# A change to a kernel

A Trainium2 kernel in raw Bass. Each change is traced through the code before it is run; then its result is given, and at the end why.

## The inputs

The reference program's inputs, by name, type and shape:

~~~text
x: float32 [12500, 16]
src: int32 [412500]
dst: int32 [412500]
edge_attr_16: float32 [412500, 16]
edge_type_8: int32 [412500]
edge_type_90: int32 [412500]
L0_gnn_Ws: float32 [16, 16]
L0_gnn_Wa: float32 [1, 48]
L0_gnn_weight: float32 [30, 16, 16]
L0_gnn_w_comp: float32 [90, 30]
L1_gnn_edge_emb: float32 [8, 256]
L1_gnn_w_ih: float32 [48, 16]
L1_gnn_w_hh: float32 [48, 16]
L1_gnn_b_ih: float32 [48]
L1_gnn_b_hh: float32 [48]
~~~

## The kernel

This version passes the check below. Parts that the changes do not touch are left out, as marked.

~~~python
import concourse.bass as bass
from concourse import mybir
from contextlib import ExitStack
from types import SimpleNamespace
F32 = mybir.dt.float32
I32 = mybir.dt.int32
BF16 = mybir.dt.bfloat16
F16 = mybir.dt.float16
ALU = mybir.AluOpType
ACT = mybir.ActivationFunctionType
AX = mybir.AxisListType.X
P = 128
D = 16
EPS = 1e-5
def build(nc, x, src, dst, edge_attr, type_8, type_90, Ws, Wa, weight, w_comp,
          edge_emb, w_ih, w_hh, b_ih, b_hh, out):
    NODES, EDGES = x.shape[0], src.shape[0]
    RELS, BASES = w_comp.shape
    TYPES = edge_emb.shape[0]
    CHUNK = 60
    CHUNKS = -(-EDGES // (P * CHUNK))
    CHUNKS += CHUNKS % 2
    COLS = CHUNKS * CHUNK
    LAST = EDGES - (P - 1) * COLS
    FULL = LAST // CHUNK // 2 * 2
    ROWS = P * COLS
    TILES = -(-NODES // P)
    TAIL = NODES - (TILES - 1) * P
    GROUP = 7
    GROUPS = TILES // GROUP
    REST = 112
    RD = D + 1
    RW = RELS * RD
    BANKS = 3
    BW = RW // BANKS
    HOT = 12
    HOTS = CHUNK // HOT
    assert TILES % GROUP == 0 and GROUPS % 2 == 0 and CHUNK % HOT == 0 and HOT % 2 == 0 and RW % BANKS == 0 and BW <= 512
    assert 0 < LAST <= COLS and TILES <= P
    PAIRS = CHUNKS // 2
    SUM_BANKS = 7
    SUM_TILES = TILES // SUM_BANKS
    assert TILES % SUM_BANKS == 0 and SUM_TILES * 2 * D <= 512 and TILES * 2 * D <= COLS
    BLOCKS = 8
# ... lines 45 to 54 stand in the diff
    ctx = ExitStack()
    with ctx:
        def sb(name, shape, dt=F32):
            return ctx.enter_context(nc.sbuf_tensor(name, shape, dt))
# ... lines 59 to 63 left out
            return [sem(f"{name}_{h}") for h in range(2)]
        relation_dram = nc.dram_tensor("relation_mats", (D * RELS, D), F32).ap()
        table0 = nc.dram_tensor("relation_table", (TILES * P * RELS, RD), F32).ap()
        table1 = nc.dram_tensor("type_table", (TILES * P * TYPES, D), F32).ap()
# ... lines 68 to 74 stand in the diff
        src_sb = sb("src_sb", [P, COLS + 2 * CHUNK], I32)
        t90_sb = sb("t90_sb", [P, COLS + 2 * CHUNK], I32)
        t8_sb = sb("t8_sb", [P, COLS + 2 * CHUNK], I32)
        dst_sb = sb("dst_sb", [P, COLS + 1], I32)
        dst_before = sb("dst_before", [P, 1], I32)
        whole = sb("whole", [P, COLS])
        ident = sb("ident", [P, P])
        ident_bf = sb("ident_bf", [P, P], BF16)
        ones = sb("ones", [P, P])
        earlier = sb("earlier", [P, P])
        iota_i = sb("iota_i", [P, P], I32)
        run_start = sb("run_start", [P, 1], I32)
# ... lines 87 to 89 left out
        wcT = sb("wcT", [BASES, RELS])
        basis = sb("basis", [BASES, D * D])
        mats = sb("mats", [RELS, D * D])
        Ws_sb = sb("Ws_sb", [D, D])
        WaT = sb("WaT", [D, 3])
        WaB = sb("WaB", [D, 3, P])
        rel_stack = sb("rel_stack", [P, RW], BF16)
# ... lines 97 to 112 stand in the diff
        source = sb("source", [P, DUO, D])
        by_in = sb("by_in", [P, DUO, RD, D])
        dst_w = sb("dst_w", [P, D])
        dst_score = sb("dst_score", [P, TILES])
        type_w = sb("type_w", [D, TYPES, D])
# ... lines 118 to 120 left out
        idx = sb("idx", [P, 2, CHUNK], I32)
        he = sb("he", [P, 2, CHUNK, D])
        rows0 = sb("rows0", [P, 2, CHUNK, RD])
        rel_w = rows0[0:D, :, :, :].rearrange("p h c f -> p (h c f)")[:, 0:RW].rearrange("p (r f) -> p r f", f=RD)
        rows1 = rows0[:, :, :, 0:D]
        he_dot = sb("he_dot", [P, CHUNK, D])
        score = sb("score", [P, CHUNK])
        weighted = he_dot
        cont = sb("cont", [P, CHUNK])
# ... lines 130 to 143 left out
        node_id = sb("node_id", [P, TILES], I32)
# ... lines 145 to 168 left out
        ps_table = [ps(f"ps_table_{h}", [P, BANKS, 512]) for h in range(2)]
# ... lines 170 to 175 left out
        weights_in, x_in, edges_in, late_in = sem("weights_in"), sem("x_in"), sem("edges_in"), sem("late_in")
# ... lines 177 to 185 left out
        idx0_set, rows0_in, rows0_used = sems("idx0_set"), sems("rows0_in"), sems("rows0_used")
# ... lines 187 to 199 left out
        idx1_set, rows1_in, cont_set = sems("idx1_set"), sems("rows1_in"), sem("cont_set")
# ... lines 201 to 204 left out
        product_mats_set, node_parts_set = sems("product_mats_set"), sem("node_parts_set")
        match_step = sems("match_step")
        keys_set, match_ps, match_sb, match_set = sems("keys_set"), sems("match_ps"), sems("match_sb"), sems("match_set")
        products_ps, products_used, rows_made = sems("products_ps"), sems("products_used"), sems("rows_made")
# ... lines 209 to 212 left out
        def wait_past(eng, signal, value):
            if not (isinstance(value, int) and value <= 0):
                eng.wait_ge(signal, value)
# ... lines 216 to 227 left out
        table0_v = table0.rearrange("(t p r) f -> p t (r f)", p=P, r=RELS)
        table1_v = table1.rearrange("(t p r) f -> p t (r f)", p=P, r=TYPES)
# ... lines 230 to 232 left out
        score_ps = ps_table[1][:, 0, :]
        match_bank = ps_misc[:, :].bitcast(F16).rearrange("p (k e) -> p k e", k=2)
        sum_banks = [ps_table[h][:, b, :] for h in range(2) for b in range(BANKS)] + [ps_misc[:, :]]
        def out_of_order(eng):
# ... lines 237 to 248 stand in the diff
            with nc.allow_non_contiguous_dma(reason="small weights, transposed once"):
                sp.wait_ge(pads_set, 1)
                sp.dma_start(wcT[:, :], w_comp.rearrange("r b -> b r")).then_inc(weights_in, 16)
# ... lines 252 to 260 left out
                sp.dma_start(relation_dram.rearrange("(i r) o -> r i o", r=RELS),
                             mats[:, :].rearrange("r (i o) -> r i o", o=D)).then_inc(mats_out, 16)
# ... lines 263 to 266 left out
                for k, part in enumerate(RIGHT_PARTS):
                    sp.dma_start(rel_stack[k * D:(k + 1) * D, :], rel_parts[:, part, :]).then_inc(stack_in, 16)
                for a, to, at in ((src, src_sb, 0), (type_90, t90_sb, 0), (dst, dst_sb, 1), (type_8, t8_sb, 0)):
                    body, last = edge_views(a)
                    sp.dma_start(to[0:REST, at:at + COLS], body[0:REST, :]).then_inc(edges_in, 16)
# ... lines 272 to 278 stand in the diff
                                 ).then_inc(late_in, 16)
                    sp.dma_start(gate_w[row:row + D, own:own + D], w[2 * D:3 * D, :].rearrange("g i -> i g")
                                 ).then_inc(late_in, 16)
                for b, row, own in ((b_ih, 2 * D, 2 * D), (b_hh, 2 * D + 1, 3 * D)):
                    b = b.rearrange("(a g) -> a g", a=1)
                    sp.dma_start(gate_w[row:row + 1, 0:2 * D], b[:, 0:2 * D]).then_inc(late_in, 16)
                    sp.dma_start(gate_w[row:row + 1, own:own + D], b[:, 2 * D:3 * D]).then_inc(late_in, 16)
                sp.dma_start(scan0[ROWS:ROWS + 1, :], zero_row[:, :]).then_inc(late_in, 16)
                sp.dma_start(scan1[ROWS:ROWS + 1, :], zero_row[:, 0:D]).then_inc(late_in, 16)
            def pair(i):
                for h in range(2):
                    sp.wait_ge(t0_dve[h], i + 1)
                    sp.wait_ge(t0_act[h], i + 1)
                    sp.dma_start(table0_v[:, bass.ds(i * 2 + h, 1), :], t0_buf[:, h:h + 1, :]).then_inc(t0_out[h], 16)
# ... lines 293 to 306 left out
            for n in range(FULL, CHUNKS):
# ... lines 308 to 311 left out
                at = min(n * CHUNK, LAST - left)
                sp.dma_start(he[P - 1:P, h, 0:left, :], he_last[:, at:at + left, :]).then_inc(he_in[h], 16)
            def sum_edges(layer, scan, width):
                rows = scan[0:ROWS, :].rearrange("(p c) f -> p c f", c=COLS)
                def load(c):
                    wait_past(sp, spread_set, c + layer * COLS)
                    sp.dma_start(edge_row[:, 0:width].unsqueeze(1), rows[:, bass.ds(c, 1), :]).then_inc(edge_in, 16)
# ... lines 319 to 328 left out
            def pair(i):
                for h in range(2):
                    sp.wait_ge(t1_sb, i * 2 + h + 1)
                    sp.dma_start(table1_v[:, tiles(i * 2 + h), :],
                                 t1_buf[:, h, :].rearrange("p (t f) -> p t f", t=GROUP)).then_inc(t1_out[h], 16)
# ... lines 334 to 347 left out
            sp.dma_start(out_v[:, TILES - GROUP:TILES - 1, :], out_buf[:, 1, 0:GROUP - 1, :]).then_inc(out_out[1], 16)
            sp.dma_start(out[(TILES - 1) * P:NODES, :], out_buf[0:TAIL, 1, GROUP - 1, :]).then_inc(out_out[1], 16)
# ... lines 350 to 352 left out
        def _(pool):
            pool.memset(ident[:, :], 0.0)
            pool.memset(earlier[:, :], 1.0).then_inc(consts_set, 1)
            pool.wait_ge(consts_set, 1)
            pool.affine_select(out=ident[:, :], in_=ident[:, :], compare_op=ALU.not_equal, fill=1.0, base=0,
# ... lines 358 to 364 stand in the diff
            pool.iota(iota_i[:, :], pattern=[[1, P]], base=0, channel_multiplier=0).then_inc(consts_set, 1)
            def stack_tile(t, h):
                for part in range(3):
                    at, count = LEFT_PARTS.index(part), LEFT_PARTS.count(part)
                    last = pool.tensor_copy(x_tile[:, h, at:at + count, :],
                                            node_parts[:, part, bass.ds(t, 1), :].to_broadcast([P, count, D]))
# ... lines 371 to 381 left out
            def gather(rows, table, index, width, landed):
                pool.sem_inc(gather_begun, 1)
                for k in range(width):
                    pool.indirect_dma_start(out=rows[:, k, :], out_offset=None, in_=table,
                                            in_offset=bass.IndirectOffsetOnAxis(ap=index[:, k:k + 1], axis=0)
                                            ).then_inc(landed, 16)
            def add_carries(layer, scan, scan_out, width):
# ... lines 389 to 391 left out
                pool.indirect_dma_start(out=scan, out_offset=bass.IndirectOffsetOnAxis(ap=fix_row[:, 0:1], axis=0),
                                        in_=carry[:, 0:width], in_offset=None, compute_op=ALU.add
# ... lines 394 to 396 left out
            def pair(i):
                for h in range(2):
                    pool.wait_ge(idx0_set[h], i + 1)
# ... lines 400 to 406 stand in the diff
            add_carries(0, scan0, scan0_out, 2 * D)
            pool.wait_ge(late_in, LATE_IN)
            def pair(i):
                for h in range(2):
# ... lines 411 to 413 left out
                    gather(sums0[:, h, :, :], scan0, group_row[:, h, :], GROUP, sums0_in[h])
# ... lines 415 to 417 left out
            def pair(i):
                for h in range(2):
                    pool.wait_ge(idx1_set[h], i + 1)
# ... lines 421 to 427 stand in the diff
            add_carries(1, scan1, scan1_out, D)
            def pair(i):
                for h in range(2):
# ... lines 431 to 433 left out
                    gather(sums1[:, h, :, :], scan1, group_row[:, h, :], GROUP, sums1_in[h])
# ... lines 435 to 438 left out
        def _(pe):
            pe.wait_ge(weights_in, WEIGHTS_IN)
            pe.matmul(ps_misc[0:RELS, 0:D * D], wcT[:, :], basis[:, :], start=True, stop=True).then_inc(mats_ps, 1)
# ... lines 442 to 478 left out
            def count_edges(i, q):
                pe.wait_ge(hot_set[q % 2], i * HOTS + q // 2 + 1)
# ... lines 481 to 485 left out
            def spread_quad(lay, m, quad, q):
                pe.wait_ge(keys_set[lay.n], m + 1)
                wait_past(pe, match_sb[lay.n], quad)
                for k in range(2):
                    for c in range(QUAD):
                        at = q * QUAD + c
                        last = pe.transpose(match_bank[:, k, c * P:(c + 1) * P],
                                            match_cols[:, k, at:at + 1].to_broadcast([P, P]), ident_f16[:, :])
                last.then_inc(match_ps[lay.n], 1)
            def products(lay, quad, b, duo):
                pe.wait_ge(match_set[lay.n], quad + 1)
                wait_past(pe, products_used[lay.n], quad * 2 + (duo - 1))
                if isinstance(quad, int) and quad == 0:
                    pe.wait_ge(product_mats_set[lay.n], 1)
# ... lines 500 to 523 stand in the diff
            def pair(i, last=False):
                for h in range(2):
                    def counts(q):
                        for k in COUNT_WITH[q]:
                            count_edges(i, h * HOTS + k)
                    if last and h == 1:
                        for k in range(HOTS):
                            count_edges(i, h * HOTS + k)
                    else:
                        chunk_by_products(layers[0], i * 2 + (h + 1), (h + 1) % 2, last, counts)
# ... lines 534 to 539 left out
            def carries(layer, width):
                pe.wait_ge(carry_step, 1 + 3 * layer)
                pe.transpose(ps_misc[0:width, 0:P], last_state[:, 0:width], ident[:, :]).then_inc(ends_ps, 1)
                pe.wait_ge(carry_step, 3 + 3 * layer)
                pe.transpose(ps_misc[:, P:P + width], carryT[0:width, :], ident[0:width, 0:width]).then_inc(carry_ps, 1)
# ... lines 545 to 570 left out
            pe.wait_ge(late_in, LATE_IN)
# ... lines 572 to 610 left out
        def _(act):
            act.wait_ge(xT_ps, 1)
            act.copy(xT[:, 0, :], xT_bank[0]).then_inc(xT_sb, 1)
            def pair(i):
                for h in range(2):
                    act.wait_ge(xT_ps, i * 2 + h + 2)
                    act.copy(xT[:, 1 - h, :], xT_bank[1 - h]).then_inc(xT_sb, 1)
                    act.wait_ge(t0_ps, i * 2 + h + 1)
                    wait_past(act, t0_out[h], i * 16)
                    act.copy(t0_buf[:, h, 2 * BW:RW], ps_table[h][:, 2, 0:BW]).then_inc(t0_act[h], 1)
# ... lines 621 to 644 stand in the diff
                pair(PAIRS - 1, True)
            chunks_out(layers[0], scan0_v, scan0_set, scan0_out)
            def pair(i):
                for h in range(2):
# ... lines 649 to 651 left out
                    act.copy(state[:, tiles(i * 2 + h), :], cat[:, h, :, D:2 * D]).then_inc(state_set, 1)
                    act.wait_ge(yT_ps, i * 2 + h + 1)
                    act.copy(catT[0:D, 0:4 * P], ps_misc[0:D, :])
                    act.copy(catT[0:D, 4 * P:GROUP * P], ps_hist[0:D, 0:(GROUP - 4) * P]).then_inc(yT_sb, 1)
                    act.wait_ge(t1_ps, i * 2 + h + 1)
                    wait_past(act, t1_out[h], i * 16)
                    act.copy(t1_buf[:, h, 0:4 * P], ps_table[h][:, 0, :])
                    act.copy(t1_buf[:, h, 4 * P:GROUP * P], ps_table[h][:, 1, 0:(GROUP - 4) * P]).then_inc(t1_sb, 1)
# ... lines 660 to 663 left out
            def pair(i):
                for h in range(2):
                    act.wait_ge(mT_ps, i * 2 + h + 1)
                    act.copy(catT[0:2 * D, 0:4 * P], ps_misc[0:2 * D, :])
                    act.copy(catT[0:2 * D, 4 * P:GROUP * P], ps_hist[0:2 * D, 0:(GROUP - 4) * P]).then_inc(mT_sb, 1)
# ... lines 669 to 678 left out
        def _(dve):
            prep_n = [0]
            def step(ins):
                prep_n[0] += 1
# ... lines 683 to 689 stand in the diff
            dve.memset(dst_sb[96:P, 1 + LAST:1 + COLS], NODES)
            dve.memset(dst_sb[:, 0:1], -1)
            dve.memset(dst_before[:, :], -1)
            dve.memset(gate_w[:, :], 0.0)
            dve.memset(zero_row[:, :], 0.0)
            dve.memset(zeros_bf[:, :], 0.0)
            dve.memset(ones[:, :], 1.0)
            dve.memset(catT[2 * D:2 * D + 2, :], 1.0)
            dve.memset(scanned[:, 1, :, :], 0.0)
            dve.memset(node_row[:, TILES:TILES + 2 * GROUP], 0)
            dve.memset(pass_on[:, 0:1], 0.0)
            dve.memset(endsT[:, :], 0.0).then_inc(pads_set, 1)
            def split(value, rest, parts):
                step(dve.tensor_copy(parts[0], value))
                step(dve.tensor_tensor(rest, value, parts[0], ALU.subtract))
                step(dve.tensor_copy(parts[1], rest))
                return dve.tensor_tensor(parts[2], rest, parts[1], ALU.subtract)
            def split_nodes(nodes):
                return split(nodes, whole[:, 0:TILES * D].rearrange("p (t f) -> p t f", f=D),
                             [node_parts[:, k, 0:TILES, :] for k in range(3)])
            dve.wait_ge(weights_in, WEIGHTS_IN)
            for k in range(3):
                last = dve.tensor_copy(WaB[:, k, :], WaT[:, k:k + 1].to_broadcast([D, P]))
            last.then_inc(wab_set, 1)
            dve.wait_ge(mats_ps, 1)
            dve.tensor_copy(mats[:, :], ps_misc[0:RELS, 0:D * D]).then_inc(mats_sb, 1)
            dve.wait_ge(consts_set, 2)
# ... lines 717 to 722 stand in the diff
            dve.tensor_copy(he_w[:, :], score_ps[:, 2 * D:3 * D])
            dve.tensor_copy(dst_w[:, :], score_ps[:, 3 * D:4 * D])
            dve.tensor_copy(rel_rows[:, :, D:RD], score_ps[0:RELS, D:2 * D].unsqueeze(2))
            step(dve.tensor_copy(rel_w[:, :, D:RD], score_ps[0:D, 0:1].unsqueeze(1).to_broadcast([D, RELS, 1])))
            dve.wait_ge(rel_in, 32)
            dve.wait_ge(x_parts_set, 1)
            split(rel_w[:, :, :].rearrange("i r f -> i (r f)"), whole[0:D, 0:RW],
                  [rel_parts[:, k, :] for k in range(3)]).then_inc(rel_parts_set, 1)
            def pair(i):
                for h in range(2):
                    dve.wait_ge(t0_ps, i * 2 + h + 1)
                    wait_past(dve, t0_out[h], i * 16)
                    dve.tensor_copy(t0_buf[:, h, 0:2 * BW].rearrange("p (b c) -> p b c", b=2),
                                    ps_table[h][:, 0:2, 0:BW]).then_inc(t0_dve[h], 1)
            pair(0)
# ... lines 738 to 745 stand in the diff
                index(layers[0], h, h, idx0_set)
            dve.wait_ge(rel_parts_set, 1)
            split(rel_rows[:, :, :].rearrange("r i o -> r o i"),
                  whole[0:RELS, 0:RD * D].rearrange("r (o i) -> r o i", i=D),
                  [rel_mats[:, k, :, :] for k in range(3)]).then_inc(product_mats_set[0], 1)
            dve.wait_ge(product_mats_set[0], 1)
            step(dve.tensor_tensor(state[:, :, :], x_sb[:, 0:TILES, :],
                                   dst_w[:, :].unsqueeze(1).to_broadcast([P, TILES, D]), ALU.mult))
            dve.tensor_reduce(dst_score[:, :], state[:, :, :], AX, ALU.add)
            step(dve.tensor_tensor(whole[:, 0:COLS - 1], dst_sb[:, 2:1 + COLS], dst_sb[:, 1:COLS], ALU.is_ge))
            step(dve.tensor_reduce(ordered[:, 1:2], whole[:, 0:COLS - 1], AX, ALU.add))
            dve.tensor_scalar(ordered[:, 2:3], ordered[:, 1:2], float(COLS - 1), None, ALU.is_equal)
            step(dve.tensor_tensor(ordered[:, 3:4], dst_sb[:, 1:2], dst_before[:, :], ALU.is_ge))
            dve.tensor_tensor(ordered[:, 0:1], ordered[:, 2:3], ordered[:, 3:4], ALU.mult).then_inc(order_set, 1)
            dve.wait_ge(order_ps, 1)
            step(dve.tensor_scalar(ordered[:, 1:2], ps_misc[:, 3 * P:3 * P + 1], float(P), None, ALU.is_lt))
# ... lines 762 to 764 left out
            step(dve.tensor_scalar(whole[:, :], dst_sb[:, 1:1 + COLS], first[:, 0:1], None, ALU.is_equal))
            step(dve.tensor_reduce(first[:, 1:2], whole[:, :], AX, ALU.add))
            dve.tensor_tensor(fix_row[:, :], run_start[:, :], first[:, 1:2], ALU.add)
            dve.tensor_scalar(first[:, 2:3], first[:, 1:2], float(COLS), None, ALU.is_equal)
            step(dve.scalar_tensor_tensor(out=first[:, 3:4], in0=dst_sb[:, 1:2], scalar=ordered[:, 2:3],
                                          in1=dst_before[:, :], op0=ALU.add, op1=ALU.is_equal))
            dve.tensor_copy(flag_cols[:, :, :], first[:, 2:4].unsqueeze(2).to_broadcast([P, 2, 2 * D])
                            ).then_inc(flags_set, 1)
            dve.wait_ge(flags_ps, 1)
            step(dve.tensor_copy(take_in[:, :], ps_misc[0:2 * D, P:2 * P]))
            step(dve.tensor_tensor(pass_on[:, 1:P], ps_misc[0:2 * D, 0:P - 1], take_in[:, 1:P], ALU.mult))
            def continues(n):
                return dve.scalar_tensor_tensor(out=cont[:, :], in0=dst_sb[:, bass.ds(n * CHUNK + 1, CHUNK)],
                                                scalar=ordered[:, 2:3], in1=dst_sb[:, col(n)],
                                                op0=ALU.add, op1=ALU.is_equal)
            def scan(h, at, f, messages):
# ... lines 781 to 806 stand in the diff
                    def done(k):
                        dve.wait_ge(match_step[lay.n], base + (2 * duo + k))
                    dve.wait_ge(products_ps[lay.n], quad * 2 + (duo + 1))
                    dve.tensor_tensor(picked[:, :, :, :],
                                      ps_table[duo][:, 0, 0:DUO * BLOCK_W].rearrange("p (t j f) -> p t j f", t=DUO, f=D),
                                      hot_tile[:, half, own:own + DUO, :].unsqueeze(3).to_broadcast(
                                          [P, DUO, BLOCK_TILES, D]), ALU.mult).then_inc(match_step[lay.n], 1)
                    done(1)
                    dve.tensor_reduce(source[:, :, :], picked[:, :, :, :].rearrange("p t j f -> p t f j"), AX, ALU.add
                                      ).then_inc(match_step[lay.n], 1)
                    done(2)
                    wait_past(dve, rows_made[lay.n], quad * 2 + duo)
                    dve.tensor_tensor(by_in[:, :, 0:lay.outs, :],
                                      ps_table[duo][:, 1:1 + DUO, 0:lay.outs * D].rearrange("p t (o i) -> p t o i", i=D),
# ... lines 821 to 841 stand in the diff
                dve.wait_ge(chunk_step, i * (2 * STEPS) + (h * STEPS + k))
            def target_parts(i, h):
                targets = dst_sb[:, bass.ds((i * 2 + h) * CHUNK + 1, CHUNK)]
                dve.tensor_scalar(dst_lo_i[:, :], targets, P - 1, None, ALU.bitwise_and)
                dve.tensor_scalar(dst_hi_i[:, :], targets, P.bit_length() - 1, None, ALU.logical_shift_right
# ... lines 847 to 851 left out
            def target_hots(i, h, q):
                b = (h * HOTS + q) % 2
                wait_past(dve, hot_used[b], i * HOTS + (h * HOTS + q) // 2)
                edges = slice(q * HOT, (q + 1) * HOT)
                for hot, part, width in ((hot_lo, dst_lo, P), (hot_hi, dst_hi, TILES)):
                    all_of = [P, HOT // 2, width, 2]
                    last = dve.tensor_tensor(hot[:, b, :, :, :],
                                             part[:, edges].rearrange("p (c e) -> p c e", e=2).unsqueeze(2).to_broadcast(all_of),
                                             iota_bf[:, 0:width, :].unsqueeze(1).to_broadcast(all_of), ALU.is_equal)
                last.then_inc(hot_set[b], 1)
            def edge_scores(i, h):
                continues(i * 2 + h)
                dve.wait_ge(he_in[h], i * HE_IN + HE_IN)
                dve.tensor_tensor(he_dot[:, :, :], he[:, h, :, :],
                                  he_w[:, :].unsqueeze(1).to_broadcast([P, CHUNK, D]), ALU.mult).then_inc(chunk_step, 1)
                chunk_done(i, h, 3)
                dve.tensor_reduce(score[:, :], he_dot[:, :, :], AX, ALU.add).then_inc(he_used[h], 1)
# ... lines 869 to 876 stand in the diff
                dve.tensor_tensor(weighted[:, :, :], rows0[:, h, :, 0:D],
                                  score[:, :].unsqueeze(2).to_broadcast([P, CHUNK, D]), ALU.mult
                                  ).then_inc(chunk_step, 1)
                wait_past(dve, scan0_out[h], i * 16)
                for f in range(D):
                    last = scan(h, D, f, rows0[:, h, :, :])
# ... lines 883 to 888 left out
            def pair(i, last=False):
                for h in range(2):
                    before = (HOTS if h == 0 else 2 * HOTS) - 1 - HOTS
                    def with_quad(q):
                        if q == 0:
                            wait_past(dve, scan0_set[1 - h], i + h)
                            wait_past(dve, hot_set[before % 2], i * HOTS + before // 2 + 1)
# ... lines 896 to 898 left out
                            scan_messages(i, h)
                        if q == 2:
                            scan_weighted(i, h)
# ... lines 902 to 908 stand in the diff
            first_rows(layers[0])
            pair(0)
            with dve.Fori(1, PAIRS - 1) as i:
                pair(i)
            pair(PAIRS - 1, True)
            def carries(layer, width, all_scanned):
                dve.wait_ge(all_scanned, PAIRS)
                dve.tensor_copy(last_state[:, 0:width], scanned[:, 1, CHUNK - 1, 0:width]).then_inc(carry_step, 1)
                dve.wait_ge(ends_ps, layer + 1)
                dve.tensor_tensor(endsT[0:width, 1:P], ps_misc[0:width, 0:P - 1], take_in[0:width, 1:P], ALU.mult
                                  ).then_inc(carry_step, 1)
                dve.wait_ge(carry_step, 2 + 3 * layer)
                dve.tensor_tensor_scan(carryT[0:width, :], pass_on[0:width, :], endsT[0:width, :], 0.0,
                                       ALU.mult, ALU.add).then_inc(carry_step, 1)
                dve.wait_ge(carry_ps, layer + 1)
                dve.tensor_copy(carry[:, 0:width], ps_misc[:, P:P + width]).then_inc(carry_set, 1)
# ... lines 925 to 936 left out
            dve.tensor_tensor(node_end[:, :], node_end[:, :], degree[:, :], ALU.mult).then_inc(node_step, 1)
            dve.wait_ge(node_step, 5)
            dve.tensor_scalar(node_end[:, :], node_end[:, :], float(ROWS), None, ALU.add).then_inc(node_step, 1)
# ... lines 940 to 942 left out
            def sum_edges(layer, width):
# ... lines 944 to 964 left out
                with out_of_order(dve):
# ... lines 966 to 973 left out
                    dve.tensor_copy(node_row[:, 0:TILES], node_id[:, :]).then_inc(node_step, 1)
# ... lines 975 to 981 left out
            def layernorm(done, group, result):
# ... lines 983 to 986 left out
                dve.tensor_scalar(stat[:, 1, :], stat[:, 0, :], -1.0 / D, None, ALU.mult).then_inc(ln_step, 1)
# ... lines 988 to 990 left out
                dve.tensor_tensor(val[:, :, :], tmp[:, :, :], tmp[:, :, :], ALU.mult).then_inc(ln_step, 1)
# ... lines 992 to 994 left out
                dve.tensor_scalar(stat[:, 3, :], stat[:, 2, :], 1.0 / D, EPS, ALU.mult, ALU.add).then_inc(var_set, 1)
# ... lines 996 to 1000 left out
            def pair(i):
                for h in range(2):
# ... lines 1003 to 1005 left out
                    dve.wait_ge(sums0_in[h], i * SUMS_IN + SUMS_IN)
                    group_rows(g + 2, h, group0_set)
                    wait_past(dve, y_set, g)
                    dve.tensor_tensor(tmp[:, :, :], sums0[:, h, :, D:2 * D],
                                      dst_score[:, tiles(g)].unsqueeze(2).to_broadcast([P, GROUP, D]), ALU.mult
# ... lines 1011 to 1020 left out
            for h in range(2):
                group_rows(h, h, group1_set)
                index(layers[1], h, h, idx1_set)
                dve.wait_ge(scan0_out[h], 16 * PAIRS)
            dve.wait_ge(late_in, LATE_IN)
# ... lines 1026 to 1034 stand in the diff
                    n = i * 2 + h
                    def with_quad(q):
                        if q == 0:
                            wait_past(dve, scan1_set[1 - h], i + h)
# ... lines 1039 to 1046 stand in the diff
                            for f in range((q - 1) * D // 2, q * D // 2):
                                last_scan = scan(h, 0, f, rows1[:, h, :, :])
# ... lines 1049 to 1055 stand in the diff
            first_rows(layers[1])
            pair(0)
            with dve.Fori(1, PAIRS - 1) as i:
                pair(i)
# ... lines 1060 to 1064 left out
            def pair(i):
                for h in range(2):
# ... lines 1067 to 1072 left out
                    dve.wait_ge(sums1_in[h], i * SUMS_IN + SUMS_IN)
# ... lines 1074 to 1084 left out
                    dve.tensor_tensor(val[:, :, :], val[:, :, :], gates[:, :, D:2 * D], ALU.mult).then_inc(ln_step, 1)
# ... lines 1086 to 1111 left out
~~~

## The check

Each version is built for the chip and then run in the instruction-level simulator with its race detector on. The run must end, and the outputs must be finite and agree with the reference within bounds. A version can fail by a data race, a semaphore race, a deadlock, NaN or inf, wrong values, a read of memory that it has not written, or a refusal by the build. The simulator fills memory that was never written with NaN and refuses most reads of bytes that still belong to an earlier tile.

## Change 1, to the kernel above

~~~diff
--- before.py
+++ after.py
@@ -45,10 +45,10 @@
     BLOCK_TILES = -(-TILES // BLOCKS)
     BLOCK_W = BLOCK_TILES * D
     QUAD, DUO = 4, 2
-    BY_PRODUCT = 16
-    BY_GATHER = CHUNK - BY_PRODUCT
-    QUADS = BY_PRODUCT // QUAD
-    assert BY_PRODUCT % QUAD == 0 and QUADS == 4 and DUO * BLOCK_W <= 512
+    QUADS = (4, 5)
+    assert DUO * BLOCK_W <= 512
+    STRIP = 32
+    assert TYPES <= STRIP
     LEFT_PARTS = (0, 0, 0, 1, 1, 1, 2, 2)
     RIGHT_PARTS = (0, 1, 2, 0, 1, 2, 0, 1)
     assert len(LEFT_PARTS) * D == P
@@ -68,7 +68,7 @@
         scan0 = nc.dram_tensor("scanned_0", (ROWS + 1, 2 * D), F32).ap()
         scan1 = nc.dram_tensor("scanned_1", (ROWS + 1, D), F32).ap()
         x_sb = sb("x_sb", [P, TILES, D])
-        node_parts = sb("node_parts", [P, 3, BLOCKS * BLOCK_TILES, D], BF16)
+        node_parts = sb("node_parts", [P, 3, TILES + 2, D], BF16)
         x_tile = sb("x_tile", [P, 2, len(LEFT_PARTS), D], BF16)
         state = sb("state", [P, TILES, D])
         cat = sb("cat", [P, 2, GROUP, 2 * D])
@@ -97,16 +97,17 @@
         he_w = sb("he_w", [P, D])
         rel_rows = sb("rel_rows", [RELS, D, RD])
         rel_mats = sb("rel_mats", [RELS, 3, RD, D], BF16)
-        emb_sb = sb("emb_sb", [TYPES, D * D])
-        type_mats = sb("type_mats", [TYPES, 3, D, D], BF16)
+        emb_sb = sb("emb_sb", [3 * STRIP, D * D])
+        type_mats = sb("type_mats", [3 * STRIP, D * D], BF16)
         ident_f16 = sb("ident_f16", [P, P], F16)
-        block_id = sb("block_id", [P, BLOCKS])
-        match_i = sb("match_i", [P, 2, BY_PRODUCT], I32)
-        match_cols = sb("match_cols", [P, 2, BY_PRODUCT], F16)
-        hot_tile = sb("hot_tile", [P, 2, BY_PRODUCT, BLOCK_TILES])
-        match_rows = sb("match_rows", [P, 2, 2, QUAD * P], F16)
+        less_key = sb("less_key", [P, BLOCKS])
+        type_i = sb("type_i", [P, 1], I32)
+        less_type = sb("less_type", [P, 2])
+        match_i = sb("match_i", [P, 2, max(QUADS) * QUAD], I32)
+        match_cols = sb("match_cols", [P, 2, max(QUADS) * QUAD], F16)
+        hot_tile = sb("hot_tile", [P, 2, max(QUADS) * QUAD, BLOCK_TILES])
         hot_key = sb("hot_key", [P, 2, BLOCKS, QUAD * P], BF16)
-        hot_type = sb("hot_type", [RELS, 2, QUAD * P], BF16)
+        hot_type = sb("hot_type", [P, 2, QUAD * P], BF16)
         rel_parts = hot_key[0:D, :, :, :].rearrange("p h g e -> p (h g e)")[:, 0:3 * RW].rearrange(
             "p (k c) -> p k c", k=3)
         picked = sb("picked", [P, DUO, BLOCK_TILES, D])
@@ -237,12 +238,15 @@
             eng.wait_ge(order_flag, 1)
             return eng.If(eng.value_load(disorder[0:1, 0:1], min_val=0, max_val=1))
         COUNT_WITH = ((0,), (1,), (2,), (3, 4))
-        assert sum(map(len, COUNT_WITH)) == HOTS and len(COUNT_WITH) == QUADS
-        WEIGHTS_IN, X_IN, EDGES_IN, LATE_IN, HE_IN = 4 * 16, 2 * 16, 13 * 16, 12 * 16, 3 * 16
-        ROWS_IN, SUMS_IN = 16 * BY_GATHER, 16 * GROUP
+        assert sum(map(len, COUNT_WITH)) == HOTS and len(COUNT_WITH) == QUADS[0]
+        WEIGHTS_IN, X_IN, EDGES_IN, LATE_IN, HE_IN = 4 * 16, 2 * 16, 13 * 16, 14 * 16, 3 * 16
+        SUMS_IN = 16 * GROUP
         layers = [
-            SimpleNamespace(n=0, types=t90_sb, kinds=RELS, mats=rel_mats, outs=RD, rows=rows0),
-            SimpleNamespace(n=1, types=t8_sb, kinds=TYPES, mats=type_mats, outs=D, rows=rows1),
+            SimpleNamespace(n=n, quads=QUADS[n], share=QUADS[n] * QUAD, at=CHUNK - QUADS[n] * QUAD, types=types,
+                            kinds=kinds, strips=strips, mats=mats, outs=outs, rows=rows)
+            for n, types, kinds, strips, mats, outs, rows in (
+                (0, t90_sb, RELS, RELS, [rel_mats[:, k, :, :].rearrange("r o i -> r (o i)") for k in range(3)], RD, rows0),
+                (1, t8_sb, TYPES, 3 * STRIP, [type_mats[:, :]], D, rows1))
         ]
         @block.sync
         def _(sp):
@@ -272,7 +276,8 @@
                     sp.dma_start(to[REST:P - 1, at:at + COLS], body[REST:P - 1, :]).then_inc(edges_in, 16)
                     sp.dma_start(to[P - 1:P, at:at + LAST], last).then_inc(edges_in, 16)
                 sp.dma_start(dst_before[1:P, :], edge_views(dst)[0][:, COLS - 1:COLS]).then_inc(edges_in, 16)
-                sp.dma_start(emb_sb[:, :], edge_emb).then_inc(late_in, 16)
+                for k in range(3):
+                    sp.dma_start(emb_sb[k * STRIP:k * STRIP + TYPES, :], edge_emb).then_inc(late_in, 16)
                 sp.dma_start(type_w[:, :, :], edge_emb.rearrange("t (m h) -> h t m", h=D)).then_inc(late_in, 16)
                 for w, row, own in ((w_ih, 0, 2 * D), (w_hh, D, 3 * D)):
                     sp.dma_start(gate_w[row:row + D, 0:2 * D], w[0:2 * D, :].rearrange("g i -> i g")
@@ -358,7 +363,7 @@
                                pattern=[[-1, P]], channel_multiplier=1)
             pool.affine_select(out=earlier[:, :], in_=earlier[:, :], compare_op=ALU.is_gt, fill=0.0, base=0,
                                pattern=[[1, P]], channel_multiplier=-1)
-            pool.iota(block_id[:, :], pattern=[[P, BLOCKS]], base=0, channel_multiplier=1,
+            pool.iota(less_key[:, :], pattern=[[-P, BLOCKS]], base=0, channel_multiplier=-1,
                       allow_small_or_imprecise_dtypes=True)
             pool.iota(node_id[:, :], pattern=[[P, TILES]], base=0, channel_multiplier=1)
             pool.iota(run_start[:, :], pattern=[[1, 1]], base=-1, channel_multiplier=COLS)
@@ -400,7 +405,7 @@
                     wait_past(pool, rows0_used[h], i)
                     for half in range(2):
                         pool.wait_ge(t0_out[half], 16 * (TILES // 2))
-                    gather(rows0[:, h, :, :], table0, idx[:, h, :], BY_GATHER, rows0_in[h])
+                    gather(rows0[:, h, :, :], table0, idx[:, h, :], layers[0].at, rows0_in[h])
             pair(0)
             with pool.Fori(1, PAIRS) as i:
                 pair(i)
@@ -421,7 +426,7 @@
                     wait_past(pool, scan1_set[h], i)
                     for half in range(2):
                         pool.wait_ge(t1_out[half], 16 * (GROUPS // 2))
-                    gather(rows1[:, h, :, :], table1, idx[:, h, :], BY_GATHER, rows1_in[h])
+                    gather(rows1[:, h, :, :], table1, idx[:, h, :], layers[1].at, rows1_in[h])
             pair(0)
             with pool.Fori(1, PAIRS) as i:
                 pair(i)
@@ -500,24 +505,24 @@
                 for t in range(DUO):
                     edges = slice((duo * DUO + t) * P, (duo * DUO + t + 1) * P)
                     for g in range(BLOCKS):
+                        width = len(range(g, TILES, BLOCKS)) * D
                         for part in range(3):
-                            pe.matmul(ps_table[duo][:, 0, t * BLOCK_W:(t + 1) * BLOCK_W], hot_key[:, b, g, edges],
-                                      node_parts[:, part, g:BLOCKS * BLOCK_TILES:BLOCKS, :],
+                            pe.matmul(ps_table[duo][:, 0, t * BLOCK_W:t * BLOCK_W + width], hot_key[:, b, g, edges],
+                                      node_parts[:, part, g:TILES:BLOCKS, :],
                                       start=(g == 0 and part == 0), stop=(g == BLOCKS - 1 and part == 2))
-                    for part in range(3):
-                        last = pe.matmul(ps_table[duo][:, 1 + t, 0:lay.outs * D], hot_type[0:lay.kinds, b, edges],
-                                         lay.mats[:, part, :, :].rearrange("r o i -> r (o i)"),
-                                         start=(part == 0), stop=(part == 2))
+                    for k, mats_part in enumerate(lay.mats):
+                        last = pe.matmul(ps_table[duo][:, 1 + t, 0:lay.outs * D], hot_type[0:lay.strips, b, edges],
+                                         mats_part, start=(k == 0), stop=(k == len(lay.mats) - 1))
                 last.then_inc(products_ps[lay.n], 1)
             def chunk_by_products(lay, m, parity, last, between=lambda q: None):
-                for q in range(QUADS):
-                    quad = m * QUADS + q
-                    if q + 1 < QUADS:
+                for q in range(lay.quads):
+                    quad = m * lay.quads + q
+                    if q + 1 < lay.quads:
                         spread_quad(lay, m, quad + 1, q + 1)
                     elif not last:
                         spread_quad(lay, m + 1, quad + 1, 0)
                     for duo in range(QUAD // DUO):
-                        products(lay, quad, q % 2, duo)
+                        products(lay, quad, (parity * lay.quads + q) % 2, duo)
                     between(q)
             spread_quad(layers[0], 0, 0, 0)
             chunk_by_products(layers[0], 0, 0, False)
@@ -621,24 +626,32 @@
             pair(0)
             with act.Fori(1, TILES // 2) as i:
                 pair(i)
-            def match_out(lay, quad, b):
-                wait_past(act, match_set[lay.n], quad - 1)
+            def one_hot(lay, quad, b):
                 act.wait_ge(match_ps[lay.n], quad + 1)
-                act.copy(match_rows[:, b, :, :], match_bank).then_inc(match_sb[lay.n], 1)
+                wait_past(act, products_ps[lay.n], quad * 2 - 2)
+                for g in range(BLOCKS):
+                    act.activation(hot_key[:, b, g, :], match_bank[:, 0, :], ACT.Abs, bias=less_key[:, g:g + 1])
+                own = slice(0, lay.strips)
+                act.activation(hot_type[own, b, :], match_bank[own, 1, :], ACT.Abs, bias=less_type[own, lay.n:lay.n + 1]
+                               ).then_inc(match_sb[lay.n], 1)
+                act.wait_ge(match_sb[lay.n], quad + 1)
+                act.activation(hot_key[:, b, :, :], hot_key[:, b, :, :], ACT.Relu, bias=ones[:, 0:1], scale=-1.0)
+                act.activation(hot_type[own, b, :], hot_type[own, b, :], ACT.Relu, bias=ones[own, 0:1], scale=-1.0
+                               ).then_inc(match_set[lay.n], 1)
             def chunks_out(lay, stored, scan_set, scan_out):
-                for q in range(QUADS + 1):
-                    match_out(lay, q, q % 2)
+                for q in range(lay.quads + 1):
+                    one_hot(lay, q, q % 2)
                 def pair(i, last=False):
                     for h in range(2):
-                        quad = (i * 2 + (h + 1)) * QUADS
+                        m = i * 2 + (h + 1)
                         if not (last and h == 1):
-                            for q in range(1, QUADS):
-                                match_out(lay, quad + q, q % 2)
+                            for q in range(1, lay.quads):
+                                one_hot(lay, m * lay.quads + q, ((h + 1) * lay.quads + q) % 2)
                         act.wait_ge(scan_set[h], i + 1)
                         act.dma_start(stored[:, col(i * 2 + h), :], scanned[:, h, :, 0:stored.shape[2]]
                                       ).then_inc(scan_out[h], 16)
                         if not last:
-                            match_out(lay, quad + QUADS, 0)
+                            one_hot(lay, (m + 1) * lay.quads, h * lay.quads % 2)
                 pair(0)
                 with act.Fori(1, PAIRS - 1) as i:
                     pair(i)
@@ -683,7 +696,8 @@
                 ins.then_inc(prep, 1)
                 dve.wait_ge(prep, prep_n[0])
             dve.memset(x_sb[:, TILES - 1, :], 0.0)
-            dve.memset(node_parts[:, :, TILES:BLOCKS * BLOCK_TILES, :], 0.0)
+            dve.memset(node_parts[:, :, TILES:TILES + 2, :], 0.0)
+            dve.memset(emb_sb[:, :], 0.0)
             for a in (src_sb, t90_sb, t8_sb):
                 dve.memset(a[96:P, LAST:COLS], 0)
                 dve.memset(a[:, COLS:COLS + 2 * CHUNK], 0)
@@ -717,6 +731,9 @@
             dve.tensor_copy(iota_bf[:, :, :], iota_i[:, :].unsqueeze(2).to_broadcast([P, P, 2]))
             dve.tensor_copy(ident_bf[:, :], ident[:, :])
             dve.tensor_copy(ident_f16[:, :], ident[:, :])
+            dve.tensor_copy(less_type[:, 0:1], less_key[:, 0:1])
+            step(dve.tensor_scalar(type_i[:, :], node_id[:, 0:1], STRIP - 1, None, ALU.bitwise_and))
+            dve.tensor_scalar(less_type[:, 1:2], type_i[:, :], -1.0, None, ALU.mult)
             dve.wait_ge(x_in, X_IN)
             split_nodes(x_sb[:, :, :]).then_inc(x_parts_set, 1)
             dve.wait_ge(scores_ps, 1)
@@ -738,8 +755,8 @@
             with dve.Fori(1, TILES // 2) as i:
                 pair(i)
             def index(lay, n, h, done):
-                edges = bass.ds(n * CHUNK, BY_GATHER)
-                dve.scalar_tensor_tensor(out=idx[:, h, 0:BY_GATHER], in0=src_sb[:, edges], scalar=float(lay.kinds),
+                edges = bass.ds(n * CHUNK, lay.at)
+                dve.scalar_tensor_tensor(out=idx[:, h, 0:lay.at], in0=src_sb[:, edges], scalar=float(lay.kinds),
                                          in1=lay.types[:, edges], op0=ALU.mult, op1=ALU.add).then_inc(done[h], 1)
             dve.wait_ge(edges_in, EDGES_IN)
             for h in range(2):
@@ -781,26 +798,20 @@
                 return dve.tensor_tensor_scan(scanned[:, h, :, at + f], cont[:, :], messages[:, :, f],
                                               scanned[:, 1 - h, CHUNK - 1, at + f:at + f + 1], ALU.mult, ALU.add)
             ROW_STEPS = 2 * QUAD // DUO
+            DUOS = QUAD // DUO
             def keys(lay, m, parity, base):
-                edges = bass.ds(m * CHUNK + BY_GATHER, BY_PRODUCT)
-                dve.tensor_scalar(match_i[:, 0, :], src_sb[:, edges], BLOCKS * P - 1, None, ALU.bitwise_and)
-                dve.tensor_scalar(match_i[:, 1, :], src_sb[:, edges], (BLOCKS * P).bit_length() - 1, None,
+                edges = bass.ds(m * CHUNK + lay.at, lay.share)
+                own = slice(0, lay.share)
+                dve.tensor_scalar(match_i[:, 0, own], src_sb[:, edges], BLOCKS * P - 1, None, ALU.bitwise_and)
+                dve.tensor_scalar(match_i[:, 1, own], src_sb[:, edges], (BLOCKS * P).bit_length() - 1, None,
                                   ALU.logical_shift_right).then_inc(match_step[lay.n], 1)
                 dve.wait_ge(match_step[lay.n], base + 1)
-                dve.tensor_copy(match_cols[:, 0, :], match_i[:, 0, :])
-                dve.tensor_copy(match_cols[:, 1, :], lay.types[:, edges])
-                dve.tensor_tensor(hot_tile[:, parity, :, :],
-                                  match_i[:, 1, :].unsqueeze(2).to_broadcast([P, BY_PRODUCT, BLOCK_TILES]),
-                                  iota_i[:, 0:BLOCK_TILES].unsqueeze(1).to_broadcast([P, BY_PRODUCT, BLOCK_TILES]),
+                dve.tensor_copy(match_cols[:, 0, own], match_i[:, 0, own])
+                dve.tensor_copy(match_cols[:, 1, own], lay.types[:, edges])
+                dve.tensor_tensor(hot_tile[:, parity, own, :],
+                                  match_i[:, 1, own].unsqueeze(2).to_broadcast([P, lay.share, BLOCK_TILES]),
+                                  iota_i[:, 0:BLOCK_TILES].unsqueeze(1).to_broadcast([P, lay.share, BLOCK_TILES]),
                                   ALU.is_equal).then_inc(keys_set[lay.n], 1)
-            def one_hot(lay, quad, b):
-                dve.wait_ge(match_sb[lay.n], quad + 1)
-                wait_past(dve, products_ps[lay.n], quad * 2 - 2)
-                for g in range(BLOCKS):
-                    dve.tensor_scalar(hot_key[:, b, g, :], match_rows[:, b, 0, :], block_id[:, g:g + 1], None,
-                                      ALU.is_equal)
-                dve.tensor_scalar(hot_type[0:lay.kinds, b, :], match_rows[0:lay.kinds, b, 1, :],
-                                  block_id[0:lay.kinds, 0:1], None, ALU.is_equal).then_inc(match_set[lay.n], 1)
             def make_rows(lay, quad, half, q, base):
                 for duo in range(QUAD // DUO):
                     own = q * QUAD + duo * DUO
@@ -821,21 +832,18 @@
                                       source[:, :, :].unsqueeze(2).to_broadcast([P, DUO, lay.outs, D]), ALU.mult
                                       ).then_inc(products_used[lay.n], 1)
                     dve.wait_ge(products_used[lay.n], quad * 2 + (duo + 1))
-                    dve.tensor_reduce(lay.rows[:, half, BY_GATHER + own:BY_GATHER + own + DUO, 0:lay.outs],
+                    dve.tensor_reduce(lay.rows[:, half, lay.at + own:lay.at + own + DUO, 0:lay.outs],
                                       by_in[:, :, 0:lay.outs, :], AX, ALU.add).then_inc(rows_made[lay.n], 1)
             def chunk_rows(lay, m, parity, last, between=lambda q: None):
-                steps = m * (QUADS * ROW_STEPS + 1) + 1
-                for q in range(QUADS):
-                    quad = m * QUADS + q
-                    if q + 1 < QUADS or not last:
-                        one_hot(lay, quad + 1, (q + 1) % 2)
-                    if q == QUADS - 2 and not last:
+                steps = m * (lay.quads * ROW_STEPS + 1) + 1
+                for q in range(lay.quads):
+                    ahead = q >= lay.quads - 2 and not last
+                    if ahead and q == lay.quads - 2:
                         keys(lay, m + 1, 1 - parity, steps + q * ROW_STEPS)
                     between(q)
-                    make_rows(lay, quad, parity, q, steps + (q * ROW_STEPS + (q >= QUADS - 2 and not last)))
+                    make_rows(lay, m * lay.quads + q, parity, q, steps + (q * ROW_STEPS + ahead))
             def first_rows(lay):
                 keys(lay, 0, 0, 0)
-                one_hot(lay, 0, 0)
                 chunk_rows(lay, 0, 0, False)
             STEPS = 5
             def chunk_done(i, h, k):
@@ -869,8 +877,8 @@
             def scan_messages(i, h):
                 n = i * 2 + h
                 dve.wait_ge(he_used[h], i + 1)
-                dve.wait_ge(rows_made[0], n * (QUADS * 2) + QUADS * 2)
-                dve.wait_ge(rows0_in[h], i * ROWS_IN + ROWS_IN)
+                dve.wait_ge(rows_made[0], n * (QUADS[0] * DUOS) + QUADS[0] * DUOS)
+                dve.wait_ge(rows0_in[h], i * (16 * layers[0].at) + 16 * layers[0].at)
                 index(layers[0], n + 2, h, idx0_set)
                 dve.tensor_tensor(score[:, :], score[:, :], rows0[:, h, :, D], ALU.add).then_inc(chunk_step, 1)
                 chunk_done(i, h, 4)
@@ -902,7 +910,7 @@
                         for k in COUNT_WITH[q]:
                             target_hots(i, h, k)
                     if last and h == 1:
-                        for q in range(QUADS):
+                        for q in range(QUADS[0]):
                             with_quad(q)
                     else:
                         chunk_rows(layers[0], i * 2 + (h + 1), 1 - h, last, with_quad)
@@ -1026,9 +1034,12 @@
             dve.wait_ge(state_set, GROUPS)
             split_nodes(state[:, :, :]).then_inc(node_parts_set, 1)
             dve.wait_ge(node_parts_set, 1)
-            emb = emb_sb[:, :].rearrange("t (m h) -> t m h", h=D)
-            split(emb, whole[0:TYPES, 0:D * D].rearrange("t (m h) -> t m h", h=D),
-                  [type_mats[:, k, :, :] for k in range(3)]).then_inc(product_mats_set[1], 1)
+            type_parts = [hot_key[0:3 * STRIP, 0, k, 0:D * D] for k in range(3)]
+            step(split(emb_sb[:, :], whole[0:3 * STRIP, 0:D * D], type_parts))
+            for k in range(3):
+                own = slice(k * STRIP, (k + 1) * STRIP)
+                last = dve.tensor_copy(type_mats[own, :], hot_key[own, 0, k, 0:D * D])
+            last.then_inc(product_mats_set[1], 1)
             dve.wait_ge(product_mats_set[1], 1)
             def pair(i, last=False):
                 for h in range(2):
@@ -1039,8 +1050,8 @@
                             continues(n).then_inc(cont_set, 1)
                         if q == 1:
                             dve.wait_ge(cont_set, n + 1)
-                            dve.wait_ge(rows_made[1], n * (QUADS * 2) + QUADS * 2)
-                            dve.wait_ge(rows1_in[h], i * ROWS_IN + ROWS_IN)
+                            dve.wait_ge(rows_made[1], n * (QUADS[1] * DUOS) + QUADS[1] * DUOS)
+                            dve.wait_ge(rows1_in[h], i * (16 * layers[1].at) + 16 * layers[1].at)
                             index(layers[1], n + 2, h, idx1_set)
                             wait_past(dve, scan1_out[h], i * 16)
                         if q in (1, 2):
@@ -1049,7 +1060,7 @@
                         if q == 2:
                             last_scan.then_inc(scan1_set[h], 1)
                     if last and h == 1:
-                        for q in range(QUADS):
+                        for q in range(QUADS[1]):
                             with_quad(q)
                     else:
                         chunk_rows(layers[1], n + 1, 1 - h, last, with_quad)
~~~

### Trace

1. Hunks in order.
   - Constants: `QUADS = (4, 5)` and `STRIP = 32`.
   - `node_parts` narrows to TILES + 2 tiles.
   - `emb_sb`/`type_mats` take 96 partitions. `less_key`, `type_i` and `less_type` are new, `match_rows` and `block_id` go, `hot_type` gets P partitions.
   - `LATE_IN` goes to 14*16. `layers` gains `quads`, `share`, `at`, `strips`, and `mats` as a list.
   - SP loads `edge_emb` three times.
   - Pool: iota of `less_key`, gathers of `layers[n].at` columns.
   - PE: narrower block matmuls, a `lay.mats` loop, parity `(parity * lay.quads + q) % 2`.
   - ACT: `one_hot` replaces `match_out`.
   - DVE: memsets, `less_type`, `index`, `keys` by share. `one_hot` is removed from `chunk_rows` and `first_rows`. Row counts and the type split change.

2. Counts. The old late total was 12 DMAs with one `emb_sb` load; three loads make 14, matching `LATE_IN`. Gathers: layer 0 has at = 60-16 = 44, layer 1 has 60-20 = 40. The waits use `16 * layers[n].at`, and the increments are one 16 per gathered column. These agree.

3. `emb_sb` is memset on DVE before the `pads_set` increment, and SP opens with `sp.wait_ge(pads_set, 1)`. The DMAs land at partitions 0, 32 and 64. Rows from TYPES to 31 of each strip stay zero, so no NaN enters the K=96 matmul. Closed.

4. Is the new one-hot arithmetic right? `less_key[p, g]` = -(128g + p). The fp16 transpose brings the key, 0 to 1023, exact in fp16. Abs gives |key - 128g - p|, 0 or at least 1. Bf16 rounding keeps 0 and 1 and never takes a larger integer below 1. Relu(1 - value) is then 1 or 0. For layer 1, `less_type` holds -(p & 31), so each of three strips selects its own part. Values hold.

5. Are `less_key`, `less_type` and `ones` written before ACT reads them? Pool's iota precedes its `consts_set` increment, and DVE waits 2 before making `less_type`. Later DVE `keys_set` leads to PE `match_ps`, which ACT waits for. All three are ordered through that chain.

6. Within `one_hot`, the last Abs raises `match_sb`, ACT waits for quad + 1, and Relu follows. The final Relu raises `match_set`, for which PE's `products` waits. Buffer reuse: quad 2 waits `products_ps` >= 2, the end of quad 0 in the same half. A bias pointer and a PSUM fp16 source are legal for ScalarE.

7. Parities with 5 quads. Initial ACT calls cover quads 0 to 5, b = 0,1,0,1,0,1. For i=0, h=0, m=1, q=1 is quad 6, b = (5+1)%2 = 0; quad 10 uses h*5%2 = 0. For h=1, m=2, quads 11 to 14 give 1,0,1,0 and quad 15 gives 1. PE's `(parity * 5 + q) % 2` agrees. On the last pair h=1 is skipped. No mismatch.

8. The block matmuls: g=0 has the widest width, BLOCK_TILES * D, and carries `start=True`, so every column is written before narrower ones add. The slice `g:TILES:BLOCKS` has the same number of tiles as `width`. Fine.

9. What left with DVE's `one_hot`? It contained `dve.wait_ge(match_sb[lay.n], quad + 1)`. In the old `chunk_rows`, at q = QUADS-2 it ran for quad m*4+3 just before `keys(lay, m + 1, ...)`. That made `match_sb` >= 4 for chunk 0: quad 3's transposes had finished and been copied out. Only then did `keys` overwrite `match_cols`.

10. `match_cols` has no chunk parity: its shape is `[P, 2, max(QUADS) * QUAD]`. Is there now any wait between PE's last read of chunk m and DVE's write for m+1? First trip, layer 0, m=0:
   - PE: spread 0; at q=0 spread 1, products 0; at q=1 spread 2, products 1; at q=2 spread 3, products 2.
   - Spread 3 reads `match_cols[:, k, at:at + 1]`, at = 12 to 15.
   - DVE: `keys(0)`; `make_rows` 0; `make_rows` 1, whose last wait on PE is `products_ps` >= 1*2+2 = 4; then q=2 with `ahead` true calls `keys(lay, 1, 1, ...)`.
   - `products_ps` = 4 shows spread 2 and products 1 done. Spread 3 comes later on PE and also needs `match_sb` >= 3 from ACT.
   - `keys` waits only for `match_step`, which DVE itself increments, then runs `dve.tensor_copy(match_cols[:, 0, own], match_i[:, 0, own])` over columns 0 to 15.

   Nothing orders that write against spread 3's reads.

11. Could `between` supply the order? For chunk 0 it is the empty default. In a middle trip, `with_quad(q)` runs after `keys`, and the printed waits at q = 1 concern `hot_used` of earlier count work, `he_used`, `rows_made`, gathers, `chunk_step` and `scan0_out`. `rows_made` is DVE's own, and PE's counts of q=1 come before spread 3. None covers it, and chunk 0 already lacks any cover.

12. Layer 1 has the same gap: `keys` runs at q=3 after `products_ps` of quad 2. PE reads columns 16 to 19 in spread 4, issued after products 2. For m=0, `products_ps` = 6 says nothing about spread 4. The trip repeats for every chunk but the last.

13. Does anything stop earlier? ACT's initial `one_hot` for quad 4 needs `keys_set` 2, which DVE reaches without waiting for ACT's later work; `scan_set[h]` needs only quads already issued. No cycle appears. In layer 1 the split uses `hot_key` half 0 as scratch after layer 0's rows are made, and layer 1's ACT writes wait on later `keys_set[1]`. Ordered.

14. Weighing: the arithmetic, counts and parities hold. The removed DVE wait on `match_sb` also protected `match_cols`, and no remaining wait replaces it. The missing order exists on every schedule, from chunk 0. If DVE runs ahead, keys of the next chunk would also be transposed and give wrong rows, but the unordered PE read and DVE write should be reported first.

Verdict before the run: it fails with a data race (chance of passing: 4 in 100).

### Result

The version failed with a data race.

~~~text
RaceCondition: Single-core race (core 0)
WRITE(match_cols) without proper synchronization with prior op READ(match_cols) which is PE instruction #643, but this WRITE is only synchronized with PE instructions through #642.
Prior Instruction I-2208 :  PE Matmult wait:S[match_sb_0]>=3 out=[dt.float16@ps_misc_set:[[1024, 128], [1, 128]]] in=[dt.float16@ident_f16_set:[[128, 128], [1, 128]], dt.float16@match_cols_set+12:[[40, 128], [0, 128]]] start_tensor_calc=True stop_tensor_calc=True is_transpose=True tile_size=(128, 128) tile_position=(0, 0) 
Current Instruction I-10416 : DVE TensorCopy wait:S[match_step_0]>=10 out=[dt.float16@match_cols_set:[[40, 128], [1, 16]]] in=[dt.int32@match_i_set:[[40, 128], [1, 16]]] 
~~~

## Trying a fix

Steps 9 to 12 found it: PE #643, waiting `match_sb_0` >= 3 and reading `match_cols` from +12, is spread 3; DVE's copy after `match_step_0` >= 10 is `keys` for chunk 1. A wait on `match_ps` inside `keys` supplies the order for both layers.

~~~diff
--- before.py
+++ after.py
@@ -807,4 +807,5 @@
                                   ALU.logical_shift_right).then_inc(match_step[lay.n], 1)
                 dve.wait_ge(match_step[lay.n], base + 1)
+                wait_past(dve, match_ps[lay.n], m * lay.quads)
                 dve.tensor_copy(match_cols[:, 0, own], match_i[:, 0, own])
                 dve.tensor_copy(match_cols[:, 1, own], lay.types[:, edges])
~~~

`match_ps` reaches `m * lay.quads` when every transpose of the earlier chunks is complete, so both copies into `match_cols` follow PE's reads. Chunk 0 skips the wait. The awaited spread needs ACT one-hots already issued before its `scan_set` wait, and rows DVE has already consumed, so no cycle appears. The counter is PE's alone and rises in order. The remaining risk is a second fault hidden in the moved ACT work or the layer 1 type split. Chance of passing: 82 in 100.

The patched version passed the check.

The run confirms that the order the message asked for is now present and that the check finds no deadlock; the patched version was not run on a chip. The patch cures the fault. It gives up DVE rewriting `match_cols` while PE still transposes a chunk's last quad. Two copies of `match_cols`, chosen by chunk parity as in `hot_tile`, would be another place to mend (not run).

## Why change 1 failed

The rule that decides the case: an engine may rewrite bytes that another engine reads only after a wait, direct or through other engines, that shows those reads complete. The Trainium skill's architecture overview says that engines run in parallel and synchronize only through semaphores, so a chip is exposed too, and wrong keys could result if DVE wrote first (not run). Before the change, `dve.wait_ge(match_sb[lay.n], quad + 1)` in DVE's `one_hot` protected these lines.

The trace in hindsight. The forecast was right. Steps 9 and 10 decided it, and the message confirms both ends of the pair that step 10 names. Step 12 recounts correctly, 2 * 2 + 2 = 6 with quad 4 still unread, but no run shows the layer 1 race. The repair's `m * lay.quads` covers that layer as well. In step 1, "narrows" rests on `TILES`, whose value is not printed. In step 11, "runs after `keys`" holds only for the call with the same q and the one after it: in layer 0 the calls for q = 0 and q = 1 come before `keys`, and none of their printed waits shows the chunk's spread 3 complete. Step 11 also places the waits of `scan_messages` at q = 1, which rests on left-out lines; chunk 0, with an empty `between`, does not need them. The patched version's pass supports the arithmetic, counts and parities of steps 2 to 8 in the simulator.

To carry over. When a stage moves to another engine, list the waits it held and check which single-copy buffers they also protected: here a wait on `match_sb` for the one-hot input was also what kept `keys` from overwriting `match_cols`.
